# A change to a kernel

A Trainium2 kernel in raw Bass. Each change is traced through the code before it is run; then its result is given, and at the end why.

## The inputs

From the reference program:

~~~python
kernel_name = 'mk_conv_preact_d2_conv_nchw192_cf5e6d'
~~~

The reference program's inputs, by name, type and shape:

~~~text
x: float32 [16, 192, 56, 56]
L0_conv_Wk: float32 [192, 192]
L0_conv_Wv: float32 [192, 192]
L0_conv_Wr: float32 [192, 192]
L0_conv_Wo: float32 [192, 192]
L0_conv_ln_g: float32 [192]
L0_conv_ln_b: float32 [192]
L0_conv_w_decay: float32 [192]
L0_conv_u: float32 [192]
L1_conv_g1: float32 [192]
L1_conv_b1: float32 [192]
L1_conv_g2: float32 [192]
L1_conv_b2: float32 [192]
L1_conv_W_in_x: float32 [384, 192]
L1_conv_W_in_z: float32 [384, 192]
L1_conv_conv_w_f: float32 [384, 4]
L1_conv_conv_b_f: float32 [384]
L1_conv_W_xproj_f: float32 [44, 384]
L1_conv_W_dt_f: float32 [384, 12]
L1_conv_dt_bias_f: float32 [384]
L1_conv_A_log_f: float32 [384, 16]
L1_conv_D_f: float32 [384]
L1_conv_conv_w_b: float32 [384, 4]
L1_conv_conv_b_b: float32 [384]
L1_conv_W_xproj_b: float32 [44, 384]
L1_conv_W_dt_b: float32 [384, 12]
L1_conv_dt_bias_b: float32 [384]
L1_conv_A_log_b: float32 [384, 16]
L1_conv_D_b: float32 [384]
L1_conv_W_out: float32 [192, 384]
L1_conv_b_out: float32 [192]
~~~

## The kernel

This version passes the check below. Parts that the changes do not touch are left out, as marked.

~~~python
from contextlib import ExitStack
import concourse.bass as bass
from concourse import mybir
F32 = mybir.dt.float32
ALU = mybir.AluOpType
ACT = mybir.ActivationFunctionType
B, C, L = 16, 192, 3136
CP, CJ = 96, 2
T, NC = 448, 7
EJ = 3
NS = 16
R = 12
CLAMP = 30.0
# ... lines 14 to 18 left out
T1 = T + 1
# ... lines 20 to 27 left out
DECAY, DUBANK, YBANK, WBANK = (0, 2), 4, 5, (6, 7)
class Waits:
    def __init__(self, e):
        self.e, self.at = e, {}
    def wait_ge(self, sem, value):
        if value > self.at.get(sem.num, 0):
            self.e.wait_ge(sem, value)
            self.at[sem.num] = value
def ch(c):
    return slice(c * T, (c + 1) * T)
def rev(ap, s):
    return ap[:, ::-1] if s else ap
def side_schedule():
# ... lines 41 to 51 left out
    def project(i, t, u):
        pe.append((t, "xp", i, 0))
        act.append((t + 0.9, "p1", i, 0))
        sp.append((t + 1.5, "cw", i, 0))
        for e in range(EJ):
            step_size(i, e, t + u[e])
        for G in range(4):
            r = PER * i - NP + 2 * G
            sp.append((max(r + 1, t + 2), "bl", i, G))
            sp.append((max(r + 3, t + 2.1), "cl", i, G))
    def gate(i, e, t):
# ... lines 63 to 106 left out
    for k, (t, name, i, e) in enumerate(plans[0]):
# ... lines 108 to 111 left out
        if t < 0:
            first = dict(used)
    return plans, jobs, first
class Steps:
    def __init__(self, plan):
        self.plan, self.next = plan, 0
    def due(self, g):
        while self.next < len(self.plan) and self.plan[self.next][0] < g + 1:
            self.next += 1
            yield self.plan[self.next - 1][1:]
# ... lines 122 to 124 left out
def build(nc, d, ctx):
    def sb(name, shape, dt=F32):
        return ctx.enter_context(nc.sbuf_tensor(name, shape, dt))
    def sem(name):
# ... lines 129 to 138 stand in the diff
    wout = sb("wout", [128, EJ, C])
    bxz = sb("bxz", [128, 3, EJ])
    xpw = [sb(f"xpw{s}", [128, EJ, 64]) for s in range(2)]
# ... lines 142 to 149 left out
    gs = sb("gs", [CP, 6, CJ])
    st = sb("st", [CP, CJ, NC, 6])
    eps = sb("eps", [128, 1])
    x1 = sb("x1", [CP, CJ, L])
    arena_n = 38656
    arena = sb("arena", [128, arena_n])
    ps = ctx.enter_context(nc.psum_tensor("ps", [128, 8, 512], F32))
    s_ld = [sem(f"x_loaded{c}") for c in range(NC)]
# ... lines 158 to 160 left out
    dd = nc.dram_tensor("taps", (2, 128, EJ, 4, 128), F32, kind="Internal").ap()
    yd = nc.dram_tensor("y_forward", (NC, 128, EJ, T), F32, kind="Internal").ap()
# ... lines 163 to 171 stand in the diff
        loads += [(xpw[s], d[f"xpw{s}"]), (wdt[s], d[f"wdt{s}"]), (Am[s], d[f"alog{s}"]),
                  (vece[s][:, 0:3, :], d[f"vece{s}"]), (tap[:, s, :], d[f"tap{s}"])]
    s_w = sem("weights_loaded")
    s_we = sem("weights_exp")
    s_wv = sem("weights_vec")
    s_wb = sem("weights_bias")
    s_wz, s_wg, s_wd = sem("zero_set"), sem("taps_built"), sem("taps_stored")
    all_w = 16 * len(loads)
    with nc.Block() as blk:
        @blk.sync
        def _(e):
            for dst, src in loads:
                e.dma_start(dst[:], src).then_inc(s_w, 16)
            for c in range(NC):
                e.dma_start(x1[:, :, ch(c)], x_of(d["x"], 0)[:, :, ch(c)]).then_inc(s_ld[c], 16)
# ... lines 187 to 190 left out
                e.dma_start(dd[s], diag[:, :, :, :]).then_inc(s_wd, 16)
                e.wait_ge(s_wd, 16 * (k + 2))
# ... lines 193 to 232 stand in the diff
                for j in range(EJ):
                    for k in range(4):
                        m = e.tensor_scalar(diag[:, j, k, :], ident[:, :], tap[:, s, 4 * j + k:4 * j + k + 1], None,
                                            ALU.mult, ALU.bypass)
                m.then_inc(s_wg, 1)
            for c in range(1, NC):
                e.wait_ge(s_ld[c], 16)
                for j in range(CJ):
                    e.bn_stats(st[:, j, c, :], x1[:, j, ch(c)])
        @blk.tensor
# ... lines 243 to 252 stand in the diff
                        m = e.matmul(ps[:, 1 + i, o:o + 1], wt[:, j, o * 128:(o + 1) * 128], vec1[:, b, j:j + 1],
                                     start=j == 0, stop=j == 1)
                    m.then_inc(s_wb, 1)
    class Norm:
        def __init__(self, ph, banks):
            self.v, self.t, self.a = sem(ph + "_stat_vec"), sem(ph + "_stat_sum"), sem(ph + "_stat_exp")
            self.pm, self.pv = (ps[0:CP, b, 0:CJ] for b in banks)
        def vector(self, e, w, base):
            w.wait_ge(self.t, 1)
            e.tensor_tensor(gs[:, 0, :], mv[:, :, 0], self.pm, ALU.subtract).then_inc(self.v, 1)
            w.wait_ge(self.v, base + 1)
            e.tensor_tensor(gs[:, 1, :], gs[:, 0, :], gs[:, 0, :], ALU.mult).then_inc(self.v, 1)
# ... lines 265 to 276 left out
        def scalar(self, e, w, base):
# ... lines 278 to 280 left out
            e.activation(gs[:, 4, :], gs[:, 3, :], ACT.Exp, scale=-0.5).then_inc(self.a, 1)
    at = [0]
    def take(*shape, parts=128):
        n = 1
        for s in shape:
            n *= s
        o = at[0]
        at[0] += n
        assert at[0] <= arena_n, at[0]
        v = arena[0:parts, o:o + n]
        if len(shape) == 2:
            v = v.rearrange("p (a b) -> p a b", a=shape[0])
# ... lines 293 to 335 stand in the diff
        w.wait_ge(b_ag, 2)
# ... lines 337 to 567 stand in the diff
    xc = take(NXC, T)
    dt = take(NDT, T)
    du = take(NDU, T)
# ... lines 571 to 581 left out
    tmp = gz[0:CP, :, :]
    plans, jobs, first = side_schedule()
# ... lines 584 to 604 left out
    def freed(w, name, i, e=0):
        _, b, k = jobs[name, i, e]
# ... lines 607 to 624 left out
    def layer1_tensor(e):
        w = Waits(e)
        n1.tensor(e, w, 0)
        steps = Steps(plan_pe)
        def job(name, i, k):
            _, b, n = jobs[name, i, k]
            w.wait_ge(c_wf[b], n)
            return ps[:, b, 0:T]
        def side(g):
            for name, i, k in steps.due(g):
                s, c = CHUNK[i]
                if name == "n1":
# ... lines 637 to 649 stand in the diff
                    o = job(name, i, k)
                    for j in range(CJ):
                        m = e.matmul(o, wx[:, j, k * 128:(k + 1) * 128], nrm[:, i % 2, j * T:j * T + T], start=j == 0,
# ... lines 653 to 693 left out
        for g in range(-2, Q + LAG):
# ... lines 695 to 710 left out
            side(g)
        side(Q + 200)
    def layer1_vector(e):
# ... lines 714 to 719 stand in the diff
                if name == "st":
                    w.wait_ge(s_ld[i], 16)
# ... lines 722 to 726 left out
                if name == "nc":
# ... lines 728 to 730 left out
                    e.tensor_tensor(o, o, ps[0:CP, b, 0:T], ALU.subtract).then_inc(c_nc, 1)
# ... lines 732 to 738 left out
                if name == "td":
# ... lines 740 to 742 left out
                    e.tensor_tensor(o, o, ps[:, b, 0:T], ALU.add).then_inc(c_wf[b], 1)
                if name == "ye":
# ... lines 745 to 749 left out
                    e.tensor_tensor(gy[:, k, :], gz[:, k, :], ps[:, YBANK, 0:T], ALU.mult).then_inc(c_yv, 1)
                if name == "ou":
# ... lines 752 to 758 stand in the diff
            w.wait_ge(c_dp, r + 1)
            w.wait_ge(s_bl[p // 2], 16 * (i + 1))
            w.wait_ge(c_sc, q - NB + 1)
            e.tensor_tensor(two(bb[:, q % NB, :]), ps[:, DUBANK, 0:T].unsqueeze(1).to_broadcast([128, 2, T]),
                            br[:, 2 * p:2 * p + 2, :], ALU.mult).then_inc(c_bv, 1)
        def scan(q):
# ... lines 765 to 781 left out
    def layer1_scalar(e):
# ... lines 783 to 785 left out
        steps = Steps(plan_act)
        def side(g):
            for name, i, k in steps.due(g):
                s, c = CHUNK[i]
                r = EJ * i + k
                if name == "ns":
# ... lines 792 to 795 left out
                    for j in range(CJ):
                        e.activation(nrm[:, i % 2, j * T:j * T + T], x1[:, j, ch(c)], ACT.Identity,
                                     scale=gs[:, 4, j:j + 1], bias=gs[:, 5, j:j + 1]).then_inc(c_ns, 1)
# ... lines 799 to 804 left out
                if name == "nr":
                    filled(w, "n2", i)
                    b = bank_of("n2", i)
                    rs = tmp[:, 2, :]
# ... lines 809 to 816 left out
                if name == "xe":
# ... lines 818 to 822 left out
                    e.activation(xh[i % 2][:, k, 3:T + 3], ps[:, b, 0:T], ACT.Identity,
                                 bias=bxz[:, 0, k:k + 1]).then_inc(c_wf[b], 1)
# ... lines 825 to 932 left out
    def layer1_pool(e):
# ... lines 934 to 936 left out
        steps = Steps(plan_pool)
        def side(g):
            for name, i, k in steps.due(g):
                r = EJ * i + k
                if name == "nm":
                    w.wait_ge(c_nr, i + 1)
                    freed(w, "n1", i)
                    for j in range(CJ):
                        o = nrm[:, i % 2, j * T:j * T + T]
                        e.tensor_tensor(o, o, tmp[:, 2, :], ALU.mult).then_inc(c_nm, 1)
                if name == "du":
                    freed(w, "t", i, k)
                    freed(w, "cv", i, k)
                    w.wait_ge(c_dp, r - NDU + 1)
                    w.wait_ge(c_bp, NP * (r - NDU + 1) - NV[NP * max(r - NDU + 1, 0)])
                    e.tensor_tensor(du[:, r % NDU, :], dt[:, r % NDT, :], xc[:, r % NXC, :],
                                    ALU.mult).then_inc(c_du, 1)
                if name == "g":
                    freed(w, "z", i, k)
                    e.tensor_tensor(gz[:, k, :], gz[:, k, :], zs[:, :], ALU.mult).then_inc(c_g, 1)
        def product(q):
            r, i, k, p, s = pair(q)
            w.wait_ge(c_du, r + 1)
            w.wait_ge(s_bl[p // 2], 16 * (i + 1))
            w.wait_ge(c_sc, q - NB + 1)
            e.tensor_tensor(two(bb[:, q % NB, :]), du[:, r % NDU, :].unsqueeze(1).to_broadcast([128, 2, T]),
                            br[:, 2 * p:2 * p + 2, :], ALU.mult).then_inc(c_bp, 1)
# ... lines 964 to 978 left out
    def layer1_sync(e, xnext, xout):
        w = Waits(e)
        for name, i, k in Steps(plan_sp).due(Q + 200):
# ... lines 982 to 1033 left out
            if name == "out":
                freed(w, "o", i, 0)
                freed(w, "o", i, 1)
                e.dma_start(xout[:, :, ch(c)], x1[:, :, ch(c)]).then_inc(s_out, 16)
                w.wait_ge(s_out, 16 * (i - NC + 1))
                e.dma_start(x1[:, :, ch(c)], xnext[:, :, ch(c)]).then_inc(s_ld[c], 16)
        w.wait_ge(s_out, 16 * NC)
        w.wait_ge(s_dg, 32)
    with nc.Fori(0, B) as b:
        xnext, xout = x_of(d["x"][1:B + 1], b), x_of(d["out"], b)
        with nc.Block() as blk:
            @blk.gpsimd
            def _(e):
# ... lines 1047 to 1052 stand in the diff
        with nc.Block() as blk:
            @blk.sync
            def _(e):
# ... lines 1056 to 1060 left out
    with nc.Block() as blk:
        @blk.sync
        def _(e):
            for k in s_ld:
                e.wait_ge(k, 16)
def kernel(**inputs):
# ... lines 1067 to 1070 left out
    l0, l1 = "L0_conv_", "L1_conv_"
    def wt(a, p):
        t = a.T
# ... lines 1074 to 1089 stand in the diff
    }
    for s, sfx in enumerate("fb"):
# ... lines 1092 to 1109 left out
~~~

## The check

Each version is built for the chip and then run in the instruction-level simulator with its race detector on. The run must end, and the outputs must be finite and agree with the reference within bounds. A version can fail by a data race, a semaphore race, a deadlock, NaN or inf, wrong values, a read of memory that it has not written, or a refusal by the build. The simulator fills memory that was never written with NaN and refuses most reads of bytes that still belong to an earlier tile.

## Change 1, to the kernel above

~~~diff
--- before.py
+++ after.py
@@ -129,10 +129,14 @@
         return ctx.enter_context(nc.semaphore(name))
     ident = sb("ident", [128, 128])
     grp = sb("grp", [CP, CP])
-    ones = sb("ones", [CP, CP])
-    cen = sb("cen", [CP, 2, CP])
-    w0 = {m: sb("w0" + m, [CP, CJ, C]) for m in "kvro"}
-    vec0 = sb("vec0", [CP, 8, CJ])
+    ones = sb("ones", [128, 128])
+    w0 = sb("w0", [CP, CJ, 3 * C])
+    wo = [sb(f"wo{k}", [128, C]) for k in range(2)]
+    lnv = sb("lnv", [128, 2, 2])
+    wuv = sb("wuv", [128, 2, 4])
+    outb = sb("outb", [CP, CJ])
+    bout = sb("bout", [CP, CJ])
+    half = sb("half", [128, 1])
     wx = sb("wx", [CP, CJ, 384])
     wz = sb("wz", [CP, CJ, 384])
     vec1 = sb("vec1", [CP, 4, CJ])
@@ -163,9 +167,9 @@
     def x_of(x, b):
         return x[bass.ds(b, 1)].rearrange("o (j p) n -> p (o j) n", p=CP)
     loads = [
-        (ident, d["c_ident"]), (grp, d["c_grp"]), (ones, d["c_ones"]), (cen, d["c_cen"]),
-        (w0["k"], d["wk"]), (w0["v"], d["wv"]), (w0["r"], d["wr"]), (w0["o"], d["wo"]),
-        (vec0[:, 0:4, :], d["vec0"]), (vec0[:, 7:8, :], d["b_out"]),
+        (ident, d["c_ident"]), (grp, d["c_grp"]), (ones, d["c_ones"]),
+        (w0[:, :, 0:C], d["wk"]), (w0[:, :, C:2 * C], d["wv"]), (w0[:, :, 2 * C:3 * C], d["wr"]),
+        (wo[0], d["wo0"]), (wo[1], d["wo1"]), (lnv, d["lnv"]), (wuv[:, :, 0:2], d["wuv"]), (bout, d["b_out"]),
         (wx, d["wx"]), (wz, d["wz"]), (vec1, d["vec1"]), (wout, d["wout"]),
     ]
     for s in range(2):
@@ -193,40 +197,39 @@
         @blk.scalar
         def _(e):
             e.wait_ge(s_w, all_w)
-            e.activation(vec0[:, 4, :], vec0[:, 2, :], ACT.Exp).then_inc(s_we, 1)
+            e.activation(wuv[:, :, 2], wuv[:, :, 0], ACT.Exp).then_inc(s_we, 1)
             for s in range(2):
                 e.activation(Am[s][:, :, :], Am[s][:, :, :], ACT.Exp).then_inc(s_we, 1)
             e.wait_ge(s_wv, 3)
-            e.activation(vec0[:, 5, :], vec0[:, 5, :], ACT.Exp).then_inc(s_we, 1)
+            e.activation(wuv[:, :, 3], wuv[:, :, 3], ACT.Exp).then_inc(s_we, 1)
         @blk.vector
         def _(e):
             e.wait_ge(s_w, all_w)
             e.wait_ge(s_we, 1)
-            e.tensor_scalar(vec0[:, 4, :], vec0[:, 4, :], -1.0, None, ALU.mult, ALU.bypass).then_inc(s_wv, 1)
+            e.tensor_scalar(wuv[:, :, 2], wuv[:, :, 2], -1.0, None, ALU.mult, ALU.bypass).then_inc(s_wv, 1)
             e.wait_ge(s_wv, 1)
-            e.tensor_tensor(vec0[:, 5, :], vec0[:, 4, :], vec0[:, 3, :], ALU.add).then_inc(s_wv, 1)
+            e.tensor_tensor(wuv[:, :, 3], wuv[:, :, 2], wuv[:, :, 1], ALU.add).then_inc(s_wv, 1)
             e.wait_ge(s_wv, 2)
-            e.tensor_scalar(vec0[:, 5, :], vec0[:, 5, :], 40.0, None, ALU.min, ALU.bypass).then_inc(s_wv, 1)
+            e.tensor_scalar(wuv[:, :, 3], wuv[:, :, 3], 40.0, None, ALU.min, ALU.bypass).then_inc(s_wv, 1)
             e.wait_ge(s_we, 4)
-            e.tensor_scalar(vec0[:, 5, :], vec0[:, 5, :], -1.0, None, ALU.add, ALU.bypass)
+            e.tensor_scalar(wuv[:, :, 3], wuv[:, :, 3], -1.0, None, ALU.add, ALU.bypass)
             e.wait_ge(s_wb, 8)
-            e.tensor_copy(vec0[:, 6, :], ps[0:CP, 0, 0:CJ])
+            e.tensor_copy(outb[:, :], ps[0:CP, 0, 0:CJ])
             e.tensor_copy(bxz[:, 0, :], ps[:, 1, 0:EJ])
             e.tensor_copy(bxz[:, 1, :], ps[:, 2, 0:EJ])
             e.tensor_scalar(bxz[:, 2, :], ps[:, 2, 0:EJ], CLAMP, None, ALU.add, ALU.bypass)
             for j in range(CJ):
-                e.tensor_scalar(w0["o"][:, j, :], w0["o"][:, j, :], vec0[:, 0, j:j + 1], None, ALU.mult, ALU.bypass)
+                e.tensor_scalar(wo[j][:, :], wo[j][:, :], lnv[:, 0, j:j + 1], -1.0, ALU.mult, ALU.mult)
                 e.tensor_scalar(wx[:, j, :], wx[:, j, :], vec1[:, 0, j:j + 1], None, ALU.mult, ALU.bypass)
                 e.tensor_scalar(wz[:, j, :], wz[:, j, :], vec1[:, 2, j:j + 1], None, ALU.mult, ALU.bypass)
             e.memset(eps[:, :], 1e-5)
+            e.memset(half[:, :], -0.6931471805599453)
             for s in range(2):
                 e.tensor_scalar(Am[s][:, :, :], Am[s][:, :, :], -1.0, None, ALU.mult, ALU.bypass)
                 e.tensor_scalar(vece[s][:, 3, :], vece[s][:, 0, :], CLAMP, None, ALU.add, ALU.bypass)
                 for j in range(EJ):
                     e.tensor_scalar(skipd[:, s, j, :], ident[:, :], vece[s][:, 2, j:j + 1], None, ALU.mult, ALU.bypass)
             e.memset(zero[:, :, :], 0.0).then_inc(s_wz, 1)
-            for b in DECAY:
-                e.memset(ps[:, b, T:T1], 0.0)
             for s in (1, 0):
                 if not s:
                     e.wait_ge(s_wd, 32)
@@ -243,10 +246,9 @@
         def _(e):
             e.wait_ge(s_w, all_w)
             for o in range(CJ):
-                for j in range(CJ):
-                    m = e.matmul(ps[0:CP, 0, o:o + 1], w0["o"][:, j, o * CP:(o + 1) * CP], vec0[:, 1, j:j + 1],
-                                 start=j == 0, stop=j == 1)
-                m.then_inc(s_wb, 1)
+                e.matmul(ps[0:CP, 0, o:o + 1], wo[0][:, o * CP:(o + 1) * CP], lnv[:, 1, 0:1], start=True, stop=False)
+                e.matmul(ps[0:CP, 0, o:o + 1], wo[1][0:64, o * CP:(o + 1) * CP], lnv[0:64, 1, 1:2], start=False,
+                         stop=True).then_inc(s_wb, 1)
             for i, (wt, b) in enumerate(((wx, 1), (wz, 3))):
                 for o in range(EJ):
                     for j in range(CJ):
@@ -293,43 +295,75 @@
         elif len(shape) == 3:
             v = v.rearrange("p (a b c) -> p a b c", a=shape[0], b=shape[1])
         return v
-    xn = take(CJ, L, parts=CP)
-    kk = take(CJ, L, parts=CP)
-    vv = take(CJ, L, parts=CP)
-    yy = take(CJ, L, parts=CP)
-    Oc = take(3, T + 1, parts=CP)
-    s1 = take(3, T, parts=CP)
-    s2 = take(4, T, parts=CP)
-    bv = take(3, T, parts=CP)
-    pp = take(3, T, parts=CP)
-    qq = take(3, T, parts=CP)
-    rc = take(3, T, parts=CP)
-    tn = take(2, T, parts=CP)
-    sems0 = range(0)
+    NU = 3 * NC
+    MID = NC // 2
+    CLOSE = [(MID, MID)] + [(s, c) for s in range(MID + 1, NC) for c in (s, NC - 1 - s)]
+    GATES = [(0, MID), (2, MID)]
+    for _s in range(MID + 1, NC):
+        GATES += [(0, _s), (0, NC - 1 - _s), (2, _s)]
+    at[0] = 0
+    ys = take(NU, T)
+    sw = take(MID + 1, T)
+    sg = take(len(GATES), T)
+    Ot = take(6, T1)
+    s1 = take(2, T1)
+    bq = take(3, 2 * T1)
+    kk = take(2, T)
+    dn = take(3, 2 * T)
+    rc = take(2, T)
+    tn = take(2, T)
+    sq = take(4, T)
+    ws = take(CJ, 3 * C, parts=CP)
+    bi = take(4)
     n0 = Norm("b", (0, 1))
-    b_xn, b_pj, b_kv, b_rt, b_rr, b_rg = (sem("b_" + k) for k in
-                                         ("xn", "project", "kv", "recept", "relu", "gate"))
-    b_ed, b_o, b_d1, b_d2, b_e1, b_e2 = (sem("b_" + k) for k in ("edge", "max", "da", "db", "ea", "eb"))
-    b_bv, b_q, b_p, b_dn, b_nu, b_ln, b_iv = (sem("b_" + k) for k in
-                                              ("bv", "q", "p", "den", "num", "ln", "inv"))
-    b_nt, b_nw, b_yf, b_yd, b_ya = (sem("b_" + k) for k in ("newt", "newton", "yfwd", "ybwd", "yadd"))
-    b_h, b_ct, b_sq, b_vt, b_rl, b_rs, b_hn, b_ot, b_xo = (sem("b_" + k) for k in
-                                                           ("h", "cent", "sq", "var", "rln", "rsq", "hn", "out", "x"))
-    b_ag = sem("b_aggr")
-    UNIT = [(0, c, j) for c in range(NC) for j in range(CJ)]
-    UNIT += [(1, c, j) for c in reversed(range(NC)) for j in range(CJ)]
-    NU = len(UNIT)
-    HALF = NU // 2
-    PROJECT = [("k", kk, 0), ("v", vv, 0), ("k", kk, 1), ("v", vv, 1)]
-    def ranks(U):
-        return [(U - HALF - 6 - 2 * r, r) for r in range(NC) if 0 <= U - HALF - 6 - 2 * r < 6]
-    ROUNDS = HALF + 6 + 2 * (NC - 1) + 6
-    def kv_done(w, c, j, which):
-        w.wait_ge(b_kv, 4 * c + 2 * j + which + 1)
-    def added(w, c, j):
-        w.wait_ge(b_yf, 2 * c + j + 1)
+    b_ag, b_in, b_ws, b_bm, b_bi = (sem("b_" + k) for k in ("aggr", "init", "scaled", "bias_sum", "bias"))
+    b_k, b_v, b_kv, b_o, b_ed, b_s2, b_s1, b_eb, b_ea = (sem("b_" + k) for k in
+                                                         ("k", "v", "kcopy", "max", "edge", "db", "da", "eb", "ea"))
+    b_bv, b_sc, b_dn, b_ca, b_ln, b_iv, b_tn, b_nw, b_y = (sem("b_" + k) for k in
+                                                           ("bv", "scan", "dennum", "carry", "ln", "inv", "newt",
+                                                            "newton", "y"))
+    b_r, b_r1, b_r2, b_r3, b_rg = (sem("b_" + k) for k in ("recept", "rrelu", "rexp", "rln", "gate"))
+    b_ha, b_h, b_mn, b_hc, b_sq, b_vr, b_rl, b_rs, b_hn, b_op, b_xo = (
+        sem("b_" + k) for k in ("hadd", "h", "mean", "cent", "sq", "var", "rln2", "rsq", "hn", "out", "x"))
+    s_sw = [sem(f"y_swapped{s}") for s in range(MID + 1)]
+    sems0 = [n0.v, n0.t, n0.a, b_ag, b_in, b_ws, b_bm, b_bi, b_k, b_v, b_kv, b_o, b_ed, b_s2, b_s1, b_eb, b_ea, b_bv,
+             b_sc, b_dn, b_ca, b_ln, b_iv, b_tn, b_nw, b_y, b_r, b_r1, b_r2, b_r3, b_rg, b_ha, b_h, b_mn, b_hc, b_sq,
+             b_vr, b_rl, b_rs, b_hn, b_op, b_xo, *s_sw, *s_ld]
+    KB, VB, JB = 4, 5, (6, 7)
+    def atile(u):
+        b = 2 * (u % 2)
+        return ps[:, b:b + 2, :].rearrange("p a b -> p (a b)")[:, 0:2 * T1]
+    def seg(ap):
+        return ap.rearrange("p (a b) -> p a b", a=2)[:, :, 1:T1]
+    def both(ap):
+        return ap.rearrange("p (a b) -> p a b", a=2)
+    def late(n):
+        s, c = CLOSE[n]
+        f = int(c != s)
+        return slice(64 * f, 64 * f + 64), f
+    def plan0():
+        pe, act, dve, pool = [], [], [], []
+        for m in range(len(GATES)):
+            t = 1 + 1.2 * m
+            pe.append((t, "r", m, 0))
+            act += [(t + 0.7, "r1", m, 0), (t + 1.2, "r2", m, 0)]
+        for s in range(MID, NC):
+            pool.append((3 * s + 6.9, "hs", s, 0))
+        for n, (s, c) in enumerate(CLOSE):
+            R = 3 * s + 6 + 0.01 * n
+            pe += [(R + 2.0, "mn", n, 0), (R + 3.0, "vr", n, 0), (R + 3.9, "o", n, 0), (R + 4.4, "o", n, 1)]
+            dve += [(R + 2.5, "hc", n, 0), (R + 3.6, "hn", n, 0), (R + 4.3, "xo", n, 0), (R + 4.7, "xo", n, 1)]
+            act += [(R + 2.8, "sq", n, 0), (R + 3.2, "rs", n, 0)]
+        return [sorted(p, key=lambda a: a[0]) for p in (pe, act, dve, pool)]
+    plan0_pe, plan0_act, plan0_dve, plan0_pool = plan0()
+    ROUNDS = 3 * NC + 12
     def layer0_vector(e):
         w = Waits(e)
+        for k in range(3):
+            e.memset(Ot[:, 2 * k, 0:1], -1e38).then_inc(b_in, 1)
+            e.memset(bq[:, k, 0:T1 + 1:T1], 0.0).then_inc(b_in, 1)
+        for k in range(2):
+            e.memset(s1[:, k, 0:1], -1e38).then_inc(b_in, 1)
         w.wait_ge(s_ld[0], 16)
         for j in range(CJ):
             e.bn_stats(st[:, j, 0, :], x1[:, j, ch(0)]).then_inc(b_ag, 1)
@@ -337,231 +371,263 @@
         for j in range(CJ):
             e.bn_aggr(mv[:, j, :], st[:, j, :, :].rearrange("p a b -> p (a b)")).then_inc(n0.v, 1)
         w.wait_ge(n0.v, n0.vector(e, w, 2))
-        def normalise(c):
-            for j in range(CJ):
-                e.tensor_scalar(xn[:, j, ch(c)], x1[:, j, ch(c)], gs[:, 4, j:j + 1], gs[:, 5, j:j + 1],
-                                ALU.mult, ALU.add).then_inc(b_xn, 1)
-        normalise(0)
-        normalise(1)
+        for i in range(CJ):
+            e.tensor_scalar(ws[:, i, :], w0[:, i, :], gs[:, 4, i:i + 1], None, ALU.mult, ALU.bypass).then_inc(b_ws, 1)
+        w.wait_ge(b_bm, 1)
+        e.tensor_copy(bi[:, 0:2], ps[:, JB[0], 0:2]).then_inc(b_bi, 1)
+        e.tensor_scalar(bi[:, 2:4], ps[:, JB[0], 2:4], CLAMP, None, ALU.add, ALU.bypass).then_inc(b_bi, 1)
+        steps = Steps(plan0_dve)
+        def side(g):
+            for name, n, k in steps.due(g):
+                s, c = CLOSE[n]
+                late_rows, f = late(n)
+                o = ps[:, JB[n % 2], 0:T]
+                ha, hm = ys[:, 3 * c, :], ys[late_rows, 3 * s + 2, :]
+                if name == "hc":
+                    w.wait_ge(b_mn, n + 1)
+                    e.tensor_tensor(ha, ha, o, ALU.subtract).then_inc(b_hc, 1)
+                    e.tensor_tensor(hm, hm, rev(o[late_rows, :], f), ALU.subtract).then_inc(b_hc, 1)
+                if name == "hn":
+                    w.wait_ge(b_rs, n + 1)
+                    e.tensor_tensor(ha, ha, o, ALU.mult).then_inc(b_hn, 1)
+                    e.tensor_tensor(hm, hm, rev(o[late_rows, :], f), ALU.mult).then_inc(b_hn, 1)
+                if name == "xo":
+                    x = x1[:, k, ch(c)]
+                    w.wait_ge(b_op, 2 * n + k + 1)
+                    e.scalar_tensor_tensor(x, o[0:CP, :], outb[:, k:k + 1], x, ALU.add, ALU.add).then_inc(b_xo, 1)
+                    w.wait_ge(b_xo, 2 * n + k + 1)
+                    e.bn_stats(st[:, k, c, :], x).then_inc(b_ag, 1)
         for U in range(ROUNDS):
-            if U % 2 == 0 and U // 2 + 2 < NC:
-                normalise(U // 2 + 2)
             if U < NU:
-                s, c, j = UNIT[U]
-                r = U % 3
-                edge = T if s else 0
-                cur = Oc[:, r, 0:T] if s else Oc[:, r, 1:T + 1]
-                w.wait_ge(b_d2, U - 2)
-                if c == (NC - 1 if s else 0):
-                    e.memset(Oc[:, r, edge:edge + 1], -1e38).then_inc(b_ed, 1)
-                    init = -1e38
-                else:
-                    ro, end = (U - 2) % 3, 0 if s else T
-                    init = Oc[:, ro, end:end + 1]
-                    w.wait_ge(b_o, U - 1)
-                    e.tensor_copy(Oc[:, r, edge:edge + 1], init).then_inc(b_ed, 1)
-                kv_done(w, c, j, 0)
-                w.wait_ge(b_ed, U + 1)
-                e.tensor_tensor_scan(rev(cur, s), vec0[:, 4, j:j + 1].to_broadcast([CP, T]), rev(kk[:, j, ch(c)], s),
-                                     init, ALU.add, ALU.max).then_inc(b_o, 1)
-            u = U - 4
-            if 0 <= u < NU:
-                s, c, j = UNIT[u]
-                t = tn[:, u % 2, :]
-                w.wait_ge(b_nt, u + 1)
-                e.scalar_tensor_tensor(t, t, 2.0, rc[:, u % 3, :], ALU.subtract, ALU.mult).then_inc(b_nw, 1)
-                if s:
-                    w.wait_ge(b_nu, u + 1)
-                    w.wait_ge(b_nw, u + 1)
-                    e.tensor_tensor(t, bv[:, u % 3, :], t, ALU.mult).then_inc(b_yd, 1)
+                s, t = divmod(U, 3)
+                w.wait_ge(b_kv, U + 1)
+                w.wait_ge(b_o, U - 2)
+                w.wait_ge(b_s1, U - 5)
+                w.wait_ge(b_ed, U - 5)
+                h = t // 2
+                e.tensor_tensor_scan(Ot[:, 2 * t + s % 2, 1:T1], wuv[:, h, 2:3].to_broadcast([128, T]),
+                                     kk[:, U % 2, :], Ot[:, 2 * t + 1 - s % 2, T:T1] if s else -1e38, ALU.add,
+                                     ALU.max).then_inc(b_o, 1)
             u = U - 2
             if 0 <= u < NU:
-                s, c, j = UNIT[u]
-                r = u % 3
-                a, b = s1[:, r, :], s2[:, u % 4, :]
-                first = c == (NC - 1 if s else 0)
-                ro, end = (u - 2) % 3, 0 if s else T - 1
-                kv_done(w, c, j, 1)
-                w.wait_ge(b_e2, u + 1)
-                w.wait_ge(b_yf, min(u - 2, HALF))
-                e.tensor_tensor(bv[:, r, :], b, vv[:, j, ch(c)], ALU.mult).then_inc(b_bv, 1)
-                if not first:
-                    w.wait_ge(b_p, u - 1)
-                e.tensor_tensor_scan(rev(qq[:, r, :], s), rev(a, s), rev(b, s),
-                                     0.0 if first else qq[:, ro, end:end + 1], ALU.mult, ALU.add).then_inc(b_q, 1)
+                w.wait_ge(b_sc, u + 1)
+                w.wait_ge(b_ca, min(u, NU - 4) + 1)
+                w.wait_ge(b_y, u - 2)
+                e.scalar_tensor_tensor(both(dn[:, u % 3, :]), seg(bq[:, u % 3, :]), wuv[:, u % 3 // 2, 3:4],
+                                       seg(atile(u)), ALU.mult, ALU.add).then_inc(b_dn, 1)
+            side(U - 0.5)
+            u = U - 1
+            if 0 <= u < NU:
+                w.wait_ge(b_eb, u + 1)
+                w.wait_ge(b_v, u + 1)
+                w.wait_ge(b_bi, 1)
+                e.scalar_tensor_tensor(bq[:, u % 3, T1 + 1:2 * T1], ps[:, VB, 0:T], bi[:, u % 3 // 2:u % 3 // 2 + 1],
+                                       bq[:, u % 3, 1:T1], ALU.add, ALU.mult).then_inc(b_bv, 1)
+            u = U - 3
+            if 0 <= u < NU:
+                t = tn[:, u % 2, :]
+                w.wait_ge(b_tn, u + 1)
+                e.scalar_tensor_tensor(t, t, 2.0, rc[:, u % 2, :], ALU.subtract, ALU.mult).then_inc(b_nw, 1)
+            u = U - 1
+            if 0 <= u < NU:
+                w.wait_ge(b_ea, u + 1)
                 w.wait_ge(b_bv, u + 1)
-                e.tensor_tensor_scan(rev(pp[:, r, :], s), rev(a, s), rev(bv[:, r, :], s),
-                                     0.0 if first else pp[:, ro, end:end + 1], ALU.mult, ALU.add).then_inc(b_p, 1)
-                w.wait_ge(b_q, u + 1)
-                e.scalar_tensor_tensor(b, b, vec0[:, 5, j:j + 1], qq[:, r, :], ALU.mult, ALU.add).then_inc(b_dn, 1)
-                w.wait_ge(b_p, u + 1)
-                e.scalar_tensor_tensor(bv[:, r, :], bv[:, r, :], vec0[:, 5, j:j + 1], pp[:, r, :],
-                                       ALU.mult, ALU.add).then_inc(b_nu, 1)
-            for k, r in ranks(U):
-                c = NC - 1 - r
-                hb = 2 + 2 * (r % 2)
-                if k == 0:
-                    w.wait_ge(b_ya, 2 * r + 2)
-                    w.wait_ge(b_rg, 2 * r + 2)
-                    for j in range(CJ):
-                        h = yy[:, j, ch(c)]
-                        e.scalar_tensor_tensor(h, h, -0.5, xn[:, j, ch(c)], ALU.mult, ALU.mult).then_inc(b_h, 1)
-                if k == 3:
-                    w.wait_ge(b_rs, r + 1)
-                    for o in range(CJ):
-                        e.tensor_tensor(yy[:, o, ch(c)], ps[0:CP, hb + o, 0:T], vv[:, 0, ch(c)],
-                                        ALU.mult).then_inc(b_hn, 1)
-                if k == 5:
-                    for o in range(CJ):
-                        x = x1[:, o, ch(c)]
-                        w.wait_ge(b_ot, 2 * r + o + 1)
-                        e.scalar_tensor_tensor(x, ps[0:CP, hb + o, 0:T], vec0[:, 6, o:o + 1], x,
-                                               ALU.add, ALU.add).then_inc(b_xo, 1)
-                        w.wait_ge(b_xo, 2 * r + o + 1)
-                        e.bn_stats(st[:, o, c, :], x).then_inc(b_ag, 1)
+                w.wait_ge(b_ca, u - 2)
+                w.wait_ge(b_in, 8)
+                e.tensor_tensor_scan(atile(u), atile(u), bq[:, u % 3, :], 0.0, ALU.mult, ALU.add).then_inc(b_sc, 1)
+            side(U)
         w.wait_ge(b_ag, 2 + 2 * NC)
         for j in range(CJ):
             e.bn_aggr(mv[:, j, :], st[:, j, :, :].rearrange("p a b -> p (a b)"))
     def layer0_tensor(e):
         w = Waits(e)
         n0.tensor(e, w, 2)
-        def product(out, name, j, c):
+        def product(b, m, s, t):
+            f, r = x1[:, :, ch(s)], x1[:, :, ch(NC - 1 - s)]
+            o = C * m
             for i in range(CJ):
-                m = e.matmul(out, w0[name][:, i, j * CP:(j + 1) * CP], xn[:, i, ch(c)], start=i == 0, stop=i == 1)
-            return m
-        def project(c, parts):
-            w.wait_ge(b_xn, 2 * c + 2)
-            for p in parts:
-                name, _, j = PROJECT[p]
-                w.wait_ge(b_kv, 4 * (c - 1) + p + 1)
-                product(ps[0:CP, p, 0:T], name, j, c).then_inc(b_pj, 1)
-        w.wait_ge(n0.v, 7)
-        project(0, range(4))
+                last = dict(start=i == 0, stop=i == 1)
+                if t == 0:
+                    k = e.matmul(ps[:, b, 0:T], ws[:, i, o:o + 128], f[:, i, :], **last)
+                if t == 1:
+                    k = e.matmul(ps[:, b, 0:T], ws[:, i, o:o + 128], rev(r[:, i, :], 1), **last)
+                if t == 2:
+                    e.matmul(ps[0:64, b, 0:T], ws[:, i, o + 128:o + C], f[:, i, :], **last)
+                    k = e.matmul(ps[64:128, b, 0:T], ws[:, i, o + 128:o + C], rev(r[:, i, :], 1), **last)
+            return k
+        def keys(u):
+            w.wait_ge(b_kv, u)
+            product(KB, 0, *divmod(u, 3)).then_inc(b_k, 1)
+        steps = Steps(plan0_pe)
+        def side(g):
+            for name, n, k in steps.due(g):
+                if name == "r":
+                    t, s = GATES[n]
+                    w.wait_ge(b_bi, 2)
+                    w.wait_ge(b_rg, n - 1)
+                    product(JB[n % 2], 2, s, t).then_inc(b_r, 1)
+                    continue
+                s, c = CLOSE[n]
+                rows, f = late(n)
+                o = ps[:, JB[n % 2], 0:T]
+                ha, hm = ys[:, 3 * c, :], rev(ys[rows, 3 * s + 2, :], f)
+                if name == "mn":
+                    w.wait_ge(b_rg, len(GATES))
+                    w.wait_ge(b_h, 3 * (s - MID) + 3)
+                    w.wait_ge(b_xo, 2 * (n - 1))
+                    w.wait_ge(b_ag, 2 + 2 * (n - 1))
+                    e.matmul(o, ones[:, :], ha, start=True, stop=False)
+                    e.matmul(o, ones[rows, :], hm, start=False, stop=True).then_inc(b_mn, 1)
+                if name == "vr":
+                    w.wait_ge(b_sq, 2 * n + 2)
+                    e.matmul(o, ones[:, :], sq[:, 2 * (n % 2), :], start=True, stop=False)
+                    e.matmul(o, ones[rows, :], rev(sq[rows, 2 * (n % 2) + 1, :], f), start=False,
+                             stop=True).then_inc(b_vr, 1)
+                if name == "o":
+                    w.wait_ge(b_hn, 2 * n + 2)
+                    w.wait_ge(b_xo, 2 * n + k)
+                    e.matmul(o[0:CP, :], wo[0][:, k * CP:(k + 1) * CP], ha, start=True, stop=False)
+                    e.matmul(o[0:CP, :], wo[1][rows, k * CP:(k + 1) * CP], hm, start=False, stop=True).then_inc(b_op, 1)
+        w.wait_ge(b_ws, 2)
+        keys(0)
+        for m in (1, 2):
+            for k in range(2):
+                o = ps[:, JB[0], 2 * (m - 1) + k:2 * (m - 1) + k + 1]
+                for i in range(CJ):
+                    g = gs[:, 5, i:i + 1]
+                    if not k:
+                        a = e.matmul(o, w0[:, i, C * m:C * m + 128], g, start=i == 0, stop=i == 1)
+                    else:
+                        e.matmul(o[0:64, :], w0[:, i, C * m + 128:C * m + C], g, start=i == 0, stop=i == 1)
+                        a = e.matmul(o[64:128, :], w0[:, i, C * m + 128:C * m + C], g, start=i == 0, stop=i == 1)
+        a.then_inc(b_bm, 1)
         for U in range(ROUNDS):
-            if U // 2 + 1 < NC:
-                project(U // 2 + 1, (0, 1) if U % 2 == 0 else (2, 3))
-            if HALF <= U < NU and U % 2 == 0:
-                r = (U - HALF) // 2
-                w.wait_ge(b_kv, 4 * NC)
-                w.wait_ge(b_rr, 2 * r)
-                for j in range(CJ):
-                    product(ps[0:CP, j, 0:T], "r", j, NC - 1 - r).then_inc(b_rt, 1)
-            for k, r in ranks(U):
-                c = NC - 1 - r
-                hb = 2 + 2 * (r % 2)
-                if k == 0:
-                    w.wait_ge(b_h, 2 * r + 2)
-                    w.wait_ge(b_xo, 2 * (r - 1))
-                    for o in range(CJ):
-                        for j in range(CJ):
-                            m = e.matmul(ps[0:CP, hb + o, 0:T], cen[:, int(j != o), :], yy[:, j, ch(c)],
-                                         start=j == 0, stop=j == 1)
-                        m.then_inc(b_ct, 1)
-                if k == 2:
-                    w.wait_ge(b_sq, 2 * r + 2)
-                    w.wait_ge(b_rl, r - 1)
-                    for j in range(CJ):
-                        m = e.matmul(ps[0:CP, 6 + r % 2, 0:T], ones[:, :], xn[:, j, ch(c)], start=j == 0, stop=j == 1)
-                    m.then_inc(b_vt, 1)
-                if k == 4:
-                    w.wait_ge(b_hn, 2 * r + 2)
-                    for o in range(CJ):
-                        for j in range(CJ):
-                            m = e.matmul(ps[0:CP, hb + o, 0:T], w0["o"][:, j, o * CP:(o + 1) * CP], yy[:, j, ch(c)],
-                                         start=j == 0, stop=j == 1)
-                        m.then_inc(b_ot, 1)
+            if U + 1 < NU:
+                keys(U + 1)
+            side(U - 0.5)
+            if U < NU:
+                w.wait_ge(b_bv, U)
+                product(VB, 1, *divmod(U, 3)).then_inc(b_v, 1)
+            side(U)
     def layer0_scalar(e):
         e.preload_act_table_set("natural_log_exp_and_others")
         w = Waits(e)
         n0.scalar(e, w, 2)
-        def project(c, parts):
-            for p in parts:
-                _, dst, j = PROJECT[p]
-                w.wait_ge(b_pj, 4 * c + p + 1)
-                e.activation(dst[:, j, ch(c)], ps[0:CP, p, 0:T], ACT.Copy).then_inc(b_kv, 1)
-        project(0, range(4))
+        def copy(u):
+            w.wait_ge(b_k, u + 1)
+            w.wait_ge(b_s2, u - 1)
+            e.activation(kk[:, u % 2, :], ps[:, KB, 0:T], ACT.Copy).then_inc(b_kv, 1)
+        steps = Steps(plan0_act)
+        def side(g):
+            for name, n, _ in steps.due(g):
+                o = ps[:, JB[n % 2], 0:T]
+                if name == "r1":
+                    w.wait_ge(b_r, n + 1)
+                    e.activation(o, o, ACT.Relu, bias=bi[:, 2 + GATES[n][0] // 2:3 + GATES[n][0] // 2]).then_inc(b_r1, 1)
+                    w.wait_ge(b_r1, n + 1)
+                    e.activation(o, o, ACT.Exp, scale=-1.0, bias=CLAMP).then_inc(b_r2, 1)
+                if name == "r2":
+                    w.wait_ge(b_r2, n + 1)
+                    e.activation(o, o, ACT.Ln, bias=1.0).then_inc(b_r3, 1)
+                    w.wait_ge(b_r3, n + 1)
+                    e.activation(sg[:, n, :], o, ACT.Exp, scale=-1.0, bias=half[:, :]).then_inc(b_rg, 1)
+                if name in ("sq", "rs"):
+                    s, c = CLOSE[n]
+                    rows, f = late(n)
+                if name == "sq":
+                    w.wait_ge(b_hc, 2 * n + 2)
+                    w.wait_ge(b_vr, n - 1)
+                    e.activation(sq[:, 2 * (n % 2), :], ys[:, 3 * c, :], ACT.Square).then_inc(b_sq, 1)
+                    e.activation(sq[rows, 2 * (n % 2) + 1, :], ys[rows, 3 * s + 2, :], ACT.Square).then_inc(b_sq, 1)
+                if name == "rs":
+                    w.wait_ge(b_vr, n + 1)
+                    e.activation(o, o, ACT.Ln, bias=eps[:, :]).then_inc(b_rl, 1)
+                    w.wait_ge(b_rl, n + 1)
+                    e.activation(o, o, ACT.Exp, scale=-0.5).then_inc(b_rs, 1)
+        copy(0)
+        for U in range(ROUNDS):
+            if U + 1 < NU:
+                copy(U + 1)
+            u = U - 2
+            if 0 <= u < NU:
+                w.wait_ge(b_dn, u + 1)
+                w.wait_ge(b_nw, u - 1)
+                e.activation(rc[:, u % 2, :], dn[:, u % 3, 0:T], ACT.Ln).then_inc(b_ln, 1)
+                w.wait_ge(b_ln, u + 1)
+                e.activation(rc[:, u % 2, :], rc[:, u % 2, :], ACT.Exp, scale=-1.0).then_inc(b_iv, 1)
+            side(U - 0.5)
+            if U < NU:
+                s, t = divmod(U, 3)
+                if U + 3 < NU:
+                    w.wait_ge(b_o, U + 1)
+                    w.wait_ge(b_s1, U - 2)
+                    e.activation(Ot[:, 2 * t + 1 - s % 2, 0:1], Ot[:, 2 * t + s % 2, T:T1], ACT.Copy).then_inc(b_ed, 1)
+                w.wait_ge(b_s2, U + 1)
+                b = bq[:, t, 1:T1]
+                e.activation(b, b, ACT.Exp).then_inc(b_eb, 1)
+                w.wait_ge(b_s1, U + 1)
+                w.wait_ge(b_dn, U - 1)
+                e.activation(both(atile(U)), s1[:, U % 2, :].unsqueeze(1).to_broadcast([128, 2, T1]), ACT.Exp,
+                             bias=wuv[:, t // 2, 2:3]).then_inc(b_ea, 1)
+            u = U - 1
+            if 0 <= u < NU - 3:
+                w.wait_ge(b_sc, u + 1)
+                e.activation(bq[:, u % 3, 0:T1 + 1:T1], atile(u)[:, T:2 * T1:T1], ACT.Copy).then_inc(b_ca, 1)
+            side(U)
+    def layer0_pool(e):
+        w = Waits(e)
+        steps = Steps(plan0_pool)
+        def side(g):
+            for _, s, _ in steps.due(g):
+                c = NC - 1 - s
+                a, m, g = ys[:, 3 * s, :], ys[:, 3 * s + 2, :], 3 * (s - MID)
+                w.wait_ge(b_y, 3 * s + 3)
+                w.wait_ge(s_sw[c], 32)
+                w.wait_ge(b_rg, 2 + 3 * (s - MID))
+                e.tensor_tensor(a, a, rev(ys[:, 3 * c + 1, :], 1), ALU.add).then_inc(b_ha, 1)
+                e.tensor_tensor(m, m, rev(sw[:, c, :], 1), ALU.add).then_inc(b_ha, 1)
+                if s == MID:
+                    n = 0
+                    w.wait_ge(b_ha, 2)
+                    e.tensor_tensor(a, a, sg[:, 0, :], ALU.mult).then_inc(b_h, 1)
+                    e.tensor_tensor(m, m, sg[:, 1, :], ALU.mult).then_inc(b_h, 2)
+                    continue
+                b = ys[:, 3 * c, :]
+                e.tensor_tensor(b, b, rev(ys[:, 3 * s + 1, :], 1), ALU.add).then_inc(b_ha, 1)
+                n = 2 + 3 * (s - MID - 1)
+                w.wait_ge(b_ha, 2 + 3 * (s - MID))
+                e.tensor_tensor(a, a, sg[:, n, :], ALU.mult).then_inc(b_h, 1)
+                e.tensor_tensor(m, m, sg[:, n + 2, :], ALU.mult).then_inc(b_h, 1)
+                e.tensor_tensor(b, b, sg[:, n + 1, :], ALU.mult).then_inc(b_h, 1)
         for U in range(ROUNDS):
             if U < NU:
-                j = UNIT[U][2]
-                a, b = s1[:, U % 3, :], s2[:, U % 4, :]
-                w.wait_ge(b_d1, U + 1)
-                e.activation(a, a, ACT.Exp, bias=vec0[:, 4, j:j + 1]).then_inc(b_e1, 1)
-                w.wait_ge(b_d2, U + 1)
-                e.activation(b, b, ACT.Exp).then_inc(b_e2, 1)
+                s, t = divmod(U, 3)
+                w.wait_ge(b_o, U + 1)
+                w.wait_ge(b_kv, U + 1)
+                w.wait_ge(b_dn, U - 2)
+                e.tensor_tensor(bq[:, t, 1:T1], kk[:, U % 2, :], Ot[:, 2 * t + s % 2, 1:T1],
+                                ALU.subtract).then_inc(b_s2, 1)
+                w.wait_ge(b_ed, U - 2)
+                w.wait_ge(b_in, 8)
+                w.wait_ge(b_ea, U - 1)
+                e.tensor_tensor(s1[:, U % 2, 1:T1], Ot[:, 2 * t + s % 2, 0:T], Ot[:, 2 * t + s % 2, 1:T1],
+                                ALU.subtract).then_inc(b_s1, 1)
+            u = U - 4
+            if 0 <= u < NU:
+                w.wait_ge(b_nw, u + 1)
+                e.tensor_tensor(ys[:, u, :], dn[:, u % 3, T:2 * T], tn[:, u % 2, :], ALU.mult).then_inc(b_y, 1)
             u = U - 2
             if 0 <= u < NU:
-                q = rc[:, u % 3, :]
-                w.wait_ge(b_dn, u + 1)
-                w.wait_ge(b_nw, u - 2)
-                e.activation(q, s2[:, u % 4, :], ACT.Ln).then_inc(b_ln, 1)
-                w.wait_ge(b_ln, u + 1)
-                e.activation(q, q, ACT.Exp, scale=-1.0).then_inc(b_iv, 1)
-            if U // 2 + 1 < NC:
-                project(U // 2 + 1, (0, 1) if U % 2 == 0 else (2, 3))
-            if HALF <= U < NU and U % 2 == 0:
-                r = (U - HALF) // 2
-                c = NC - 1 - r
-                w.wait_ge(b_rt, 2 * r + 2)
-                for j in range(CJ):
-                    o = xn[:, j, ch(c)]
-                    k = 3 * (2 * r + j)
-                    e.activation(o, ps[0:CP, j, 0:T], ACT.Relu, bias=CLAMP).then_inc(b_rr, 1)
-                    w.wait_ge(b_rr, 2 * r + j + 1)
-                    e.activation(o, o, ACT.Exp, scale=-1.0, bias=CLAMP).then_inc(b_rc, 1)
-                    w.wait_ge(b_rc, 2 * (2 * r + j) + 1)
-                    e.activation(o, o, ACT.Ln, bias=1.0).then_inc(b_rc, 1)
-                    w.wait_ge(b_rc, 2 * (2 * r + j) + 2)
-                    e.activation(o, o, ACT.Exp, scale=-1.0).then_inc(b_rg, 1)
-            for k, r in ranks(U):
-                c = NC - 1 - r
-                hb = 2 + 2 * (r % 2)
-                if k == 1:
-                    for o in range(CJ):
-                        w.wait_ge(b_ct, 2 * r + 2)
-                        e.activation(xn[:, o, ch(c)], ps[0:CP, hb + o, 0:T], ACT.Square).then_inc(b_sq, 1)
-                if k == 2:
-                    rs = vv[:, 0, ch(c)]
-                    w.wait_ge(b_vt, r + 1)
-                    e.activation(rs, ps[0:CP, 6 + r % 2, 0:T], ACT.Ln, bias=eps[0:CP, :]).then_inc(b_rl, 1)
-                    w.wait_ge(b_rl, r + 1)
-                    e.activation(rs, rs, ACT.Exp, scale=-0.5).then_inc(b_rs, 1)
-    def layer0_pool(e):
-        w = Waits(e)
-        for U in range(ROUNDS):
-            if U < NU:
-                s, c, j = UNIT[U]
-                r = U % 3
-                cur = Oc[:, r, 0:T] if s else Oc[:, r, 1:T + 1]
-                prv = Oc[:, r, 1:T + 1] if s else Oc[:, r, 0:T]
-                w.wait_ge(b_o, U + 1)
-                w.wait_ge(b_p, U - 2)
-                e.tensor_tensor(s1[:, r, :], prv, cur, ALU.subtract).then_inc(b_d1, 1)
-                w.wait_ge(b_iv, U - 3)
-                w.wait_ge(b_nt, U - 3)
-                e.tensor_tensor(s2[:, U % 4, :], kk[:, j, ch(c)], cur, ALU.subtract).then_inc(b_d2, 1)
-            u = U - 4
-            if 0 <= u < HALF:
-                s, c, j = UNIT[u]
-                w.wait_ge(b_nw, u + 1)
-                w.wait_ge(b_nu, u + 1)
-                e.tensor_tensor(yy[:, j, ch(c)], bv[:, u % 3, :], tn[:, u % 2, :], ALU.mult).then_inc(b_yf, 1)
-            u = U - 3
-            if 0 <= u < NU:
                 w.wait_ge(b_iv, u + 1)
-                w.wait_ge(b_yf, min(u - 1, HALF))
-                w.wait_ge(b_ya, u - 1 - HALF)
-                e.tensor_tensor(tn[:, u % 2, :], s2[:, u % 4, :], rc[:, u % 3, :], ALU.mult).then_inc(b_nt, 1)
-            u = U - 4
-            if HALF <= u < NU:
-                s, c, j = UNIT[u]
-                ya = yy[:, j, ch(c)]
-                w.wait_ge(b_yd, u - HALF + 1)
-                added(w, c, j)
-                e.tensor_tensor(ya, ya, tn[:, u % 2, :], ALU.add).then_inc(b_ya, 1)
-    b_rc = sem("b_rchain")
-    sems0 = [n0.v, n0.t, n0.a, b_xn, b_pj, b_kv, b_rt, b_rr, b_rg, b_rc, b_ed, b_o, b_d1, b_d2, b_e1, b_e2, b_bv, b_q,
-             b_p, b_dn, b_nu, b_ln, b_iv, b_nt, b_nw, b_yf, b_yd, b_ya, b_h, b_ct, b_sq, b_vt, b_rl, b_rs, b_hn,
-             b_ot, b_xo, b_ag, *s_ld]
+                w.wait_ge(b_y, u - 1)
+                e.tensor_tensor(tn[:, u % 2, :], dn[:, u % 3, 0:T], rc[:, u % 2, :], ALU.mult).then_inc(b_tn, 1)
+            side(U)
+    def layer0_sync(e):
+        for s in range(MID + 1):
+            e.wait_ge(b_y, 3 * s + 3)
+            for f in range(2):
+                e.dma_start(sw[64 - 64 * f:128 - 64 * f, s, :],
+                            ys[64 * f:64 * f + 64, 3 * s + 2, :]).then_inc(s_sw[s], 16)
     at[0] = 0
     nrm = take(2, CJ * T, parts=CP)
     xh = [take(EJ, T + 3) for _ in range(2)]
@@ -637,13 +703,13 @@
                     w.wait_ge(c_ns, 2 * i + 2)
                     o = job(name, i, k)
                     for j in range(CJ):
-                        m = e.matmul(o[0:CP, :], ones[:, :], nrm[:, i % 2, j * T:j * T + T], start=j == 0, stop=j == 1)
+                        m = e.matmul(o[0:CP, :], ones[0:CP, 0:CP], nrm[:, i % 2, j * T:j * T + T], start=j == 0, stop=j == 1)
                     m.then_inc(c_wt, 1)
                 if name == "n2":
                     w.wait_ge(c_nq, 2 * i + 2)
                     o = job(name, i, k)
                     for j in range(CJ):
-                        m = e.matmul(o[0:CP, :], ones[:, :], tmp[:, j, :], start=j == 0, stop=j == 1)
+                        m = e.matmul(o[0:CP, :], ones[0:CP, 0:CP], tmp[:, j, :], start=j == 0, stop=j == 1)
                     m.then_inc(c_wt, 1)
                 if name == "x":
                     w.wait_ge(c_nm, 2 * i + 2)
@@ -714,6 +780,8 @@
         w = Waits(e)
         w.wait_ge(n1.v, n1.vector(e, w, 0))
         e.memset(xh[0][:, :, 0:3], 0.0).then_inc(c_pad, 1)
+        for b in DECAY:
+            e.memset(ps[:, b, T:T1], 0.0)
         steps = Steps(plan_dve)
         def side(g):
             for name, i, k in steps.due(g):
@@ -752,7 +820,7 @@
                     filled(w, "o", i, k)
                     b = bank_of("o", i, k)
                     x = x1[:, k, ch(c)]
-                    e.scalar_tensor_tensor(x, ps[0:CP, b, 0:T], vec0[:, 7, k:k + 1], x, ALU.add,
+                    e.scalar_tensor_tensor(x, ps[0:CP, b, 0:T], bout[:, k:k + 1], x, ALU.add,
                                            ALU.add).then_inc(c_wf[b], 1)
         def product(q):
             r, i, k, p, s = pair(q)
@@ -1047,6 +1115,7 @@
                 for q in sems1:
                     e.sem_clear(range(q.num, q.num + 1))
                 layer0_pool(e)
+            blk.sync(layer0_sync)
             blk.scalar(layer0_scalar)
             blk.vector(layer0_vector)
             blk.tensor(layer0_tensor)
@@ -1074,16 +1143,20 @@
         return np.ascontiguousarray(t.reshape(t.shape[0] // p, p, t.shape[1]).transpose(1, 0, 2))
     def cols(names, p):
         return np.ascontiguousarray(np.stack([v[n].reshape(-1, p).T for n in names], axis=1))
+    def tiles(names):
+        return np.ascontiguousarray(np.stack(
+            [np.stack([v[n][0:128], np.concatenate([v[n][128:]] * 2)], axis=1) for n in names], axis=1))
     arrays = {
         "x": np.concatenate([v["x"].reshape(B, C, L), np.zeros((1, C, L), v["x"].dtype)]),
         "c_ident": np.eye(128, dtype=np.float32),
         "c_grp": np.kron(np.eye(CP // 6), np.ones((6, 6)) / 6).astype(np.float32),
-        "c_ones": np.full((CP, CP), 1.0 / C, np.float32),
-        "c_cen": np.stack([np.eye(CP) - 1.0 / C, np.full((CP, CP), -1.0 / C)], axis=1).astype(np.float32),
+        "c_ones": np.full((128, 128), 1.0 / C, np.float32),
         "wk": wt(v[l0 + "Wk"], CP), "wv": wt(v[l0 + "Wv"], CP),
-        "wr": wt(v[l0 + "Wr"], CP), "wo": wt(v[l0 + "Wo"], CP),
-        "vec0": cols([l0 + "ln_g", l0 + "ln_b", l0 + "w_decay", l0 + "u"], CP),
-        "b_out": cols([l1 + "b_out"], CP),
+        "wr": wt(v[l0 + "Wr"], CP), "wo0": np.ascontiguousarray(v[l0 + "Wo"].T[0:128]),
+        "wo1": np.ascontiguousarray(np.concatenate([v[l0 + "Wo"].T[128:]] * 2)),
+        "lnv": tiles([l0 + "ln_g", l0 + "ln_b"]),
+        "wuv": np.ascontiguousarray(tiles([l0 + "w_decay", l0 + "u"]).transpose(0, 2, 1)),
+        "b_out": np.ascontiguousarray(v[l1 + "b_out"].reshape(CJ, CP).T),
         "wx": wt(v[l1 + "W_in_x"], CP), "wz": wt(v[l1 + "W_in_z"], CP),
         "vec1": cols([l1 + "g1", l1 + "b1", l1 + "g2", l1 + "b2"], CP),
         "wout": wt(v[l1 + "W_out"], 128),
~~~

### Trace

1. Hunks, in order.
- Allocations: `cen`, dict `w0` and `vec0` go; wide `w0`, `wo`, `lnv`, `wuv`, `outb`, `bout`, `half` come; `ones` grows to [128, 128].
- `loads` follows those names.
- Setup on scalar, vector and tensor: `wuv`, `outb`, `wo`, `half`; the PSUM memset of the `DECAY` banks moves into `layer1_vector`.
- Layer 0 is rewritten as 21 units (`NU = 3 * NC`), with banks 0 to 3 for `atile`, `KB` 4, `VB` 5, `JB` (6, 7), side plans from `plan0`, new semaphores, and `layer0_sync`.
- Layer 1 takes `ones[0:CP, 0:CP]` and `bout`; the host arrays change to match.

2. Setup. Who writes `wuv` columns 2 and 3? The scalar Exp writes column 2 from loaded column 0, the vector ops chain through `s_wv` 1, 2, 3, and the last Exp makes `s_we` reach 4, which vector awaits. The bias matmuls read `wo` before vector scales it: vector waits `s_wb` 8, and the tensor loop gives 2 + 6 = 8. This closes.

3. Arena, in fp32 words: ys 9408, sw 1792, sg 11*448 = 4928, Ot 2694, s1 898, bq 2694, kk 896, dn 2688, rc 896, tn 896, sq 1792, ws 1152, bi 4. The total is 30738, below 38656.

4. Main rounds, operands. `scalar_tensor_tensor` for dn takes `seg(bq)` from SBUF and `seg(atile)` from PSUM, so one PSUM input. The scan takes `atile` and `bq`, again one. bv takes one from bank 5. Pool touches only SBUF. Legal by the PSUM page of the Trainium skill.

5. Main rounds, u = 0, 1, 2. PE issues keys(0), the bias sums, keys(1) after `b_kv` 1, then v(0). Scalar copies K to `kk`; vector scans Ot and raises `b_o`; Pool raises `b_s2` and `b_s1`; scalar Exp raises `b_eb` and `b_ea`; vector bv waits `b_eb` 1 and `b_v` 1; the scan waits `b_ea` 1 and `b_in` 8 (3*2 + 2 = 8). Can ea of unit 2 overwrite bank pair 0 too soon? It waits `b_dn` U-1 = 1, which dn(0) supplies in vector round 2, before vector needs `b_ea` 3 in round 3. No cycle here. The carry `bq[:, u % 3, 0:T1 + 1:T1]` writes columns 0 and 449 after `b_sc`, and the scan of u+3 waits `b_ca` u+1.

6. Gates. GATES has 2 + 3*3 = 11 entries. Gate n waits `b_rg` n-1, so bank JB[n % 2] is free of gate n-2. Bank 6 first holds the bias sums, which vector evacuates before `b_bi` 2, and gate 0 waits for that. Plan times end near 14.2, ahead of the first "mn" at 17.

7. Pool "hs". At s = 3 `b_ha` gains 2 and `b_h` gains 1 + 2 = 3; "mn" for n = 0 waits 3*(0)+3 = 3. At s = 4 `b_ha` reaches 5, and the wait is 2 + 3 = 5. The two DMAs of `s_sw[c]` reach 32 together. `ys[:, 3*MID+2]` is changed in place only after `s_sw[3]` 32. Counts agree.

8. Side plan for closing. CLOSE is (3,3), (4,4), (4,2), (5,5), (5,1), (6,6), (6,0), and `R = 3 * s + 6 + 0.01 * n`. So n = 0 has R = 15, n = 1 has 18.01, n = 2 has 18.02: n = 1 and n = 2 share s = 4 and differ by 0.01. Each list is sorted by time, so the entries of 1 and 2 interleave. Do the waits, which count as though n ran one after another, survive that order?

9. PE entries for "o":
- n = 0: 18.9 and 19.4.
- n = 1: 21.91 (k 0) and 22.41 (k 1).
- n = 2: 21.92 (k 0) and 22.42 (k 1).
The PE order is therefore o(1,0), o(2,0), o(1,1), o(2,1).
Vector entries for "xo": 19.3 and 19.7 for n = 0, then 22.31 (1,0), 22.32 (2,0), 22.71 (1,1), 22.72 (2,1).
`Steps.due` hands out entries strictly in list order, so the round in which `side` is called cannot change this.

10. Earlier entries of n = 1, 2. "mn" for n = 1 waits `b_xo` 0, for n = 2 `b_xo` 2 and `b_ag` 4, which both xo's of n = 0 supply. "hc" waits `b_mn` 2 and 3, "sq" waits `b_hc` 4 and 6, "vr" waits `b_sq` 4 and 6, "rs" waits `b_vr`, "hn" waits `b_rs`. All are in the order n = 1, n = 2 on each engine, so these run. For n = 0: o(0,0) gives `b_op` 1, xo(0,0) gives `b_xo` 1, o(0,1) waits `b_xo` 1, xo(0,1) gives `b_xo` 2.

11. Now the interleaved part, from `w.wait_ge(b_xo, 2 * n + k)` in "o" and `w.wait_ge(b_op, 2 * n + k + 1)` in "xo".
- o(1,0): needs `b_xo` 2, present. `b_op` becomes 3.
- xo(1,0): needs `b_op` 3, present. `b_xo` becomes 3.
- o(2,0): needs `b_xo` 2*2+0 = 4; the value is 3. PE's `Waits` has seen at most 2 on this semaphore, so the wait is emitted.
- xo(2,0), next on vector: needs `b_op` 2*2+0+1 = 5; the value is 3.

PE can raise `b_op` only behind o(2,0); vector can raise `b_xo` only behind xo(2,0). No other engine increments either semaphore. Each queue runs its waits in program order, so both stop for good.

12. Could vector get a fourth `b_xo` otherwise? xo(1,1) sits at 22.71, behind xo(2,0) at 22.32, and would itself need o(1,1), which is behind o(2,0). The two closing side calls per round preserve the same order. The cycle stands on every schedule.

13. Remaining places. Layer 1 reads `ones[0:CP, 0:CP]`, all 1/C, as before. The `DECAY` memset in layer 1 covers column T, which `atile` overwrites each layer 0; whether a later printed wait orders it with the readers lies in left-out lines. It comes after the stall anyway.

14. Weighing. No race or illegal operand was found in the traced accesses before this point; the circular wait between o(2,0) on PE and xo(2,0) on vector is certain in the first batch item and met first. The version should stop in layer 0 with PE waiting for `b_xo` 4 and vector for `b_op` 5.

Verdict before the run: it deadlocks (chance of passing: 4 in 100).

### Result

The version deadlocked.

~~~text
DeadlockException: Deadlock detected!
simulate(): machine quiescent with 55 timeline(s) still parked — deadlock:
  core 0 I-1005: parked on SemWait { wait: SyncWait { sync_type: semaphore, id: 148, ant_name: Some("b_cent"), wait_mode: sem_ge_imm, wait_value: Some(8), wait_reg: None }, receive_overhead_ns: 8 }
  core 0 I-1429: parked on SemWait { wait: SyncWait { sync_type: semaphore, id: 154, ant_name: Some("b_out"), wait_mode: sem_ge_imm, wait_value: Some(5), wait_reg: None }, receive_overhead_ns: 7 }
[cut]
~~~

## Trying a fix

Step 11 found this: `b_out` 5 is `b_op` for xo(2,0). `b_cent` 8 is `b_hc` for sq(3), stuck behind it; the PE line is cut. The offset in `R` must place each second member's output steps behind the first's, for all three pairs.

~~~diff
--- before.py
+++ after.py
@@ -351,5 +351,5 @@
             pool.append((3 * s + 6.9, "hs", s, 0))
         for n, (s, c) in enumerate(CLOSE):
-            R = 3 * s + 6 + 0.01 * n
+            R = 3 * s + 6 + 0.01 * n + 0.8 * int(c != s)
             pe += [(R + 2.0, "mn", n, 0), (R + 3.0, "vr", n, 0), (R + 3.9, "o", n, 0), (R + 4.4, "o", n, 1)]
             dve += [(R + 2.5, "hc", n, 0), (R + 3.6, "hn", n, 0), (R + 4.3, "xo", n, 0), (R + 4.7, "xo", n, 1)]
~~~

For n = 2 the "o" entries move to 22.72 and 23.22 and the "xo" entries to 23.12 and 23.52, all behind those of n = 1. The later pairs shift alike, and the last "xo" at 29.56 stays below `ROUNDS` 33. "mn" for n = 3 at 23.03 precedes xo(2,1), but needs only `b_xo` 4, from n = 1. The risk is a hidden race or a layer 1 fault, such as the moved `DECAY` memset; a pass is more likely than not. Chance of passing: 72 in 100.

The patched version passed the check.

The run confirms that the counts hold once each pair's second "o" and "xo" entries follow the first's; it was not run on a chip. The patch cures the fault. It shifts all side entries of the second member by 0.8, not only the output steps, and so gives up the interleaving of the two output jobs. The counts in the "o" and "xo" waits are another place to mend: they could be taken from each step's position in the sorted lists. No run tested single hunks of the change.

## Why change 1 failed

The rule comes from the code: a counted wait must reach the position of the awaited increment in issue order, and must not need an increment that can come only after the waiting step. A count computed from an index gives that position only while the lists keep the index's order. In the earlier kernel `2 * r + o + 1` was sound, because both halves of a rank were issued together. A chip, not run, would hang too: the circular wait needs no particular timing.

The trace in hindsight. Steps 8, 9 and 11 decided it, and they hold. Recounting confirms the plan times 21.91, 21.92, 22.31 and 22.32, the arena total of 30738, the 11 gates, and the `b_h` and `b_ha` sums. The result settles step 11's vector wait; the PE wait for `b_xo` 4 is not in the printed part of the message. Step 13 left the order of the `DECAY` memset to left-out lines. The patched version leaves that memset as it is and passed, so the check raised no objection to it.

To carry over. When a change puts steps into time-sorted lists per engine and waits on counts computed from an index, write out the sorted order where the steps of two items interleave, and compare each wait with the increment's real position in that order.
